# A change to a kernel

A Trainium2 kernel in Tile. Each change is traced through the code before it is run; then its result is given, and at the end why.

## The inputs

The reference program's inputs, by name, type and shape:

~~~text
L0_attn_x: float32 [4, 512, 256]
L0_attn_wq_codes: float32 [256, 2048]
L0_attn_wq_scales: float32 [8, 2048]
L0_attn_bq: float32 [2048]
L0_attn_wk_codes: float32 [256, 2048]
L0_attn_wk_scales: float32 [8, 2048]
L0_attn_bk: float32 [2048]
L0_attn_wv_codes: float32 [256, 2048]
L0_attn_wv_scales: float32 [8, 2048]
L0_attn_bv: float32 [2048]
L0_attn_wo_codes: float32 [2048, 256]
L0_attn_wo_scales: float32 [64, 256]
L0_attn_bo: float32 [256]
L0_ffn_router_w: float32 [64, 256]
L0_ffn_router_bias: float32 [64]
L0_ffn_gate_w: float32 [64, 64, 256]
L0_ffn_up_w: float32 [64, 64, 256]
L0_ffn_down_w: float32 [64, 256, 64]
L0_ffn_sh_gate_w: float32 [2, 256, 256]
L0_ffn_sh_up_w: float32 [2, 256, 256]
L0_ffn_sh_down_w: float32 [2, 256, 256]
~~~

## The kernel

This version passes the check below.

~~~python
from contextlib import ExitStack
from itertools import cycle
import concourse.bass as bass
import concourse.tile as tile
from concourse import mybir
from concourse.masks import make_identity
from concourse._compat import with_exitstack
F32 = mybir.dt.float32
FR = mybir.dt.float32r
BF = mybir.dt.bfloat16
U32 = mybir.dt.uint32
AF = mybir.ActivationFunctionType
ALU = mybir.AluOpType
AX = mybir.AxisListType
PSUM = bass.MemoryType.PSUM
DRAM = bass.MemoryType.DRAM
B, S, D = 4, 512, 256
H, HD = 16, 128
N = B * S
NT = N // 128
TB = S // 128
E, K, F, CAP = 64, 4, 64, 32
G = E // 4
NSLOT = E * CAP
XW = D + 2 * E
NEG = -3.0e38
ISQ = 1.0 / (HD ** 0.5)
EPS = 1e-5
XB, HB, WB, PB, TBUF, SH2, WE1, WE2, NSA = 3, 2, 2, 5, 3, 2, 7, 8, 2
@with_exitstack
def macaron_kernel(ctx, tc, x_in, cqk_in, sqk_in, cvo_in, svo_in, bqkv_in, rows_in, rw_in, gu_in, dn_in, sh_in, out):
    nc = tc.nc
    PE, ACT, DVE, POOL = nc.tensor, nc.scalar, nc.vector, nc.gpsimd
    const = ctx.enter_context(tc.tile_pool(name="const", bufs=1))
    common = ctx.enter_context(tc.tile_pool(name="common", bufs=1))
    psum = ctx.enter_context(tc.tile_pool(name="psum", bufs=1, space=PSUM))
    dram = ctx.enter_context(tc.tile_pool(name="dram", bufs=1, space=DRAM))
    NB = dict(pj=3, s=2, pt=2, av=1)
    def bank(tag):
        t = psum.tile([128, 512], F32, name=tag, tag=tag, bufs=NB[tag])
        return t
    def mm3(o, lh, ll, rh, rl, start, stop):
        PE.matmul(o, lhsT=lh, rhs=rh, start=start, stop=False)
        PE.matmul(o, lhsT=lh, rhs=rl, start=False, stop=False)
        PE.matmul(o, lhsT=ll, rhs=rh, start=False, stop=stop)
    xs = const.tile([128, NT, D], F32)
    xv = x_in.rearrange("b (i p) d -> p (b i) d", p=128)
    for t in range(TB):
        (nc.sync if t % 2 == 0 else nc.scalar).dma_start(xs[:, t, :], xv[:, t, :])
    rw = const.tile([128, 2, E], F32)
    nc.scalar.dma_start(rw, rw_in)
    rbias = const.tile([128, E], F32)
    nc.sync.dma_start(rbias, rows_in[0:1, 0:E].partition_broadcast(128))
    bqkv = const.tile([128, 3, H], F32)
    nc.sync.dma_start(bqkv, bqkv_in)
    obias = const.tile([128, D], F32)
    ident = const.tile([128, 128], F32)
    make_identity(nc, ident)
    mhalf = const.tile([128, TB], F32)
    POOL.memset(mhalf, -0.5)
    trif = const.tile([E, E], F32)
    POOL.memset(trif, 1.0)
    POOL.affine_select(out=trif, in_=trif, pattern=[[1, E]], compare_op=ALU.is_gt, fill=0.0, base=0, channel_multiplier=-1)
    rampr = const.tile([E, S], F32)
    POOL.iota(rampr, pattern=[[-1, S]], base=N, channel_multiplier=0, allow_small_or_imprecise_dtypes=True)
    t4 = const.tile([128, NT], F32)
    POOL.iota(t4, pattern=[[K * 128, NT]], base=0, channel_multiplier=K, allow_small_or_imprecise_dtypes=True)
    before = const.tile([E, E], BF)
    POOL.tensor_copy(before, trif)
    identb = const.tile([128, 128], BF)
    POOL.tensor_copy(identb, ident)
    mask4 = const.tile([128, 4], F32)
    POOL.memset(mask4, 1.0)
    POOL.affine_select(out=mask4, in_=mask4, pattern=[[-32, 4]], compare_op=ALU.is_ge, fill=0.0, base=0, channel_multiplier=1)
    POOL.affine_select(out=mask4, in_=mask4, pattern=[[32, 4]], compare_op=ALU.is_ge, fill=0.0, base=31, channel_multiplier=-1)
    shh = const.tile([128, 3072], FR)
    shl = const.tile([128, 3072], FR)
    xw_d = [dram.tile([N + 1, XW], F32, name=f"xw{f}") for f in range(2)]
    z_d = [dram.tile([N * K, D], F32, name=f"z{f}") for f in range(2)]
    wqk_d = dram.tile([H, 128, 1024], F32)
    wvo_d = dram.tile([H // 2, 2, 128, 1024], F32)
    rt = [dict(cnt=None, top=None) for f in range(2)]
    nx = {}
    def layernorm(b, key, ffn, tag="pj", own=None):
        mv = common.tile([128, TB, 2], F32, name="mv", bufs=2)
        rs = common.tile([128, TB], F32, name="rs", bufs=2)
        rstd = common.tile([128, TB], F32, name="rstd", bufs=2)
        for i in range(TB):
            st = common.tile([128, 6], F32, name="st", bufs=2)
            DVE.bn_stats(st, xs[:, b * TB + i, :])
            DVE.bn_aggr(mv[:, i, :], st)
        DVE.tensor_scalar(rs, mv[:, :, 1], EPS, None, ALU.add)
        POOL.tensor_tensor(rstd, rs, mhalf, ALU.pow)
        yield
        xn = common.tile([128, TB, D], F32, name="xn", bufs=2)
        for i in range(TB):
            DVE.tensor_scalar(xn[:, i, :], xs[:, b * TB + i, :], mv[:, i, 0:1], rstd[:, i:i + 1], ALU.subtract, ALU.mult)
        yield
        xh, xl = [own.tile([128, 2, S], FR, name=nm_ + "o") if own is not None else
                  common.tile([128, 2, S], FR, name=nm_, bufs=XB) for nm_ in ("xh", "xl")]
        xf = common.tile([128, 2, S], F32, name="xf", bufs=1) if ffn else None
        for c in range(2):
            p = bank(tag)
            for i in range(TB):
                PE.transpose(p[:, i * 128:(i + 1) * 128], xn[:, i, c * 128:(c + 1) * 128], ident)
            if ffn:
                ACT.copy(xf[:, c, :], p)
            ACT.copy(xh[:, c, :], p)
            if ffn:
                POOL.tensor_tensor(xl[:, c, :], xf[:, c, :], xh[:, c, :].bitcast(F32), ALU.subtract)
            else:
                DVE.tensor_tensor(xl[:, c, :], p, xh[:, c, :].bitcast(F32), ALU.subtract)
            yield
        nx[key] = (xn, xf, xh, xl)
    def routing(f, b, tag="pj"):
        R = rt[f]
        xn, xf, _, _ = nx[f, b]
        nc.sync.dma_start(
            xw_d[f][b * S:(b + 1) * S, 0:D].rearrange("(i p) d -> p i d", p=128), xn)
        lg = bank(tag)
        lg3 = lg[:, 0:TB * E].rearrange("p (i e) -> p i e", e=E)
        for i in range(TB):
            for c in range(2):
                PE.matmul(lg3[:, i, :], lhsT=xf[:, c, i * 128:(i + 1) * 128], rhs=rw[:, c, :],
                          start=c == 0, stop=c == 1)
        lb = common.tile([128, TB, E], F32, name="lb")
        DVE.tensor_tensor(lb, lg3, rbias[:, None, :].to_broadcast([128, TB, E]), ALU.add)
        mx = common.tile([128, TB], F32, name="mx")
        DVE.tensor_reduce(mx, lg3, AX.X, ALU.max)
        ex = common.tile([128, TB, E], F32, name="ex")
        DVE.tensor_tensor(ex, lg3, mx[:, :, None].to_broadcast([128, TB, E]), ALU.subtract)
        yield
        m8 = common.tile([128, TB, 8], F32, name="m8")
        for i in range(TB):
            DVE.max(m8[:, i, :], lb[:, i, :])
        POOL.memset(m8[:, :, K:8], NEG)
        mr = common.tile([128, TB, E], F32, name="mr")
        for i in range(TB):
            DVE.match_replace(mr[:, i, :], m8[:, i, :], lb[:, i, :], -3.3e38)
        sel = common.tile([128, TB, E], BF, name="sel")
        DVE.tensor_tensor(sel, lb, mr, ALU.not_equal)
        yield
        tp = psum.tile([128, 1024], BF, name="selp", tag=tag, bufs=NB[tag])
        for i in range(TB):
            PE.transpose(tp[0:E, i * 128:(i + 1) * 128], sel[:, i, :], identb)
        wk = common.tile([E, CAP + S], F32, name="wk")
        if R["top"] is None:
            POOL.memset(wk[:, 0:CAP], 0.0)
        else:
            DVE.tensor_copy(wk[:, 0:CAP], R["top"])
        DVE.scalar_tensor_tensor(wk[:, CAP:CAP + S], rampr, float(-b * S), tp[0:E, 0:S], ALU.add, ALU.mult)
        selt = common.tile([E, S], BF, name="selt")
        ACT.copy(selt, tp[0:E, 0:S])
        top = common.tile([E, CAP], F32, name="top", bufs=2)
        for r in range(CAP // 8):
            DVE.max(top[:, 8 * r:8 * r + 8], wk)
            if r < CAP // 8 - 1:
                DVE.match_replace(wk, top[:, 8 * r:8 * r + 8], wk, -1.0)
        R["top"] = top
        yield
        wd = common.tile([128, TB, 2, E], F32, name="wd")
        ACT.activation(ex, ex, AF.Exp)
        DVE.tensor_tensor(ex, ex, sel, ALU.mult)
        sm = common.tile([128, TB], F32, name="sm")
        DVE.tensor_reduce(sm, ex, AX.X, ALU.add)
        rsm = common.tile([128, TB], F32, name="rsm")
        DVE.reciprocal(rsm, sm)
        DVE.scalar_tensor_tensor(wd[:, :, 0, :], ex, 0.5, rsm[:, :, None].to_broadcast([128, TB, E]), ALU.mult, ALU.mult)
        kp = bank(tag)
        kp3 = kp[:, 0:TB * E].rearrange("p (i e) -> p i e", e=E)
        for i in range(TB):
            PE.matmul(kp3[:, i, :], lhsT=selt[:, i * 128:(i + 1) * 128], rhs=before, start=True, stop=True)
        DVE.tensor_tensor(wd[:, :, 1, :], kp3, t4[:, b * TB:(b + 1) * TB, None].to_broadcast([128, TB, E]), ALU.add)
        nc.sync.dma_start(
            xw_d[f][b * S:(b + 1) * S, D:XW].rearrange("(i p) e -> p i e", p=128),
            wd.rearrange("p i u e -> p i (u e)"))
        yield
    HS = S // 2
    def shared_ffn(f, b, tags=("pj",), eng=POOL):
        _, _, xh, xl = nx[f, b]
        tg = cycle(tags)
        for half in range(2):
            ts_ = slice(half * HS, half * HS + HS)
            hh = common.tile([128, 4, HS], FR, name="hh", bufs=HB)
            hl = common.tile([128, 4, HS], FR, name="hl", bufs=HB)
            for fc in range(4):
                gp = bank(next(tg))
                for base in (0, 1):
                    o = gp[:, base * HS:base * HS + HS]
                    for c in range(2):
                        sl = slice(base * 1024 + c * 512 + fc * 128, base * 1024 + c * 512 + fc * 128 + 128)
                        mm3(o, shh[:, sl], shl[:, sl], xh[:, c, ts_], xl[:, c, ts_], c == 0, c == 1)
                sg = common.tile([128, HS], F32, name="sg", bufs=2)
                ACT.activation(sg, gp[:, 0:HS], AF.Silu)
                hf = common.tile([128, HS], F32, name="hf", bufs=2)
                DVE.tensor_tensor(hf, sg, gp[:, HS:2 * HS], ALU.mult)
                ACT.copy(hh[:, fc, :], hf)
                eng.tensor_tensor(hl[:, fc, :], hf, hh[:, fc, :].bitcast(F32), ALU.subtract)
                yield
            op = bank(next(tg))
            for i in range(2):
                for fc in range(4):
                    sl = slice(i * 128, (i + 1) * 128)
                    ws = slice(2048 + fc * 256, 2048 + fc * 256 + 256)
                    mm3(op[:, i * D:i * D + D], hh[:, fc, sl], hl[:, fc, sl], shh[:, ws], shl[:, ws], fc == 0, fc == 3)
            t0 = b * TB + half * 2
            xt = xs[:, t0:t0 + 2, :]
            DVE.scalar_tensor_tensor(xt, op.rearrange("p (i d) -> p i d", i=2), 0.5, xt, ALU.mult, ALU.add)
            yield
    ZR = 512
    def clear(f, pool):
        zero = pool.tile([128, D], F32, name="zero")
        POOL.memset(zero, 0.0)
        for q in range(N * K // ZR):
            nc.sync.dma_start(
                z_d[f][q * ZR:(q + 1) * ZR, :].rearrange("(p r) d -> p r d", p=128),
                zero[:, None, :].to_broadcast([128, ZR // 128, D]))
            yield
    def experts(f, pool, wbufs):
        R = rt[f]
        tp = bank("pt")
        PE.transpose(tp[0:CAP, 0:E], R["top"], ident[0:E, 0:E])
        tki = pool.tile([128, G], U32, name="tki")
        tv = tp[0:CAP, 0:E].rearrange("c (g j) -> c j g", j=4)
        tk = pool.tile([128, G], F32, name="tk")
        for j in range(4):
            DVE.tensor_scalar(tk[32 * j:32 * j + 32, :], tv[:, j, :], 0.0, -1.0, ALU.max, ALU.mult)
        DVE.tensor_scalar(tki, tk, float(N), None, ALU.add)
        scat = []
        T = {}
        yield
        def take(g):
            wgu = pool.tile([128, 2, 4, 2 * F], F32, name="wgu", bufs=wbufs)
            nc.sync.dma_start(wgu, gu_in[g])
            if g % 2 == 0:
                wdn = pool.tile([128, 4, D], F32, name="wdn", bufs=(wbufs + 1) // 2)
                nc.sync.dma_start(wdn, dn_in[g // 2])
                T["dn"] = wdn
            wdn = T["dn"]
            xg = pool.tile([128, XW], F32, name="xg", bufs=6)
            POOL.indirect_dma_start(out=xg, out_offset=None, in_=xw_d[f],
                                    in_offset=bass.IndirectOffsetOnAxis(ap=tki[:, g:g + 1], axis=0))
            T[g] = [wgu, wdn, xg]
        def turn(g):
            xg = T[g][2]
            tp = bank("pt")
            for c in range(2):
                PE.transpose(tp[:, c * 128:(c + 1) * 128], xg[:, c * 128:(c + 1) * 128], ident)
            xgt = pool.tile([128, 2, 128], F32, name="xgt", bufs=3)
            ACT.copy(xgt.rearrange("p c s -> p (c s)"), tp[:, 0:256])
            T[g].append(xgt)
        def widen(g):
            wgu, _, xg, xgt = T[g]
            gu = bank("s")
            for c in range(2):
                for j in range(4):
                    PE.matmul(gu[32 * j:32 * j + 32, 0:2 * F], lhsT=xgt[:, c, 32 * j:32 * j + 32],
                              rhs=wgu[:, c, j, :], start=c == 0, stop=c == 1)
            sg = pool.tile([128, F], F32, name="esg", bufs=2)
            ACT.activation(sg, gu[:, 0:F], AF.Silu)
            if g % 2 == 0:
                T["h", g // 2] = pool.tile([128, 2, F], F32, name="eh", bufs=2)
            hi = DVE.tensor_tensor(T["h", g // 2][:, g % 2, :], sg, gu[:, F:2 * F], ALU.mult).ins
            with tc.issue_after(hi):
                wp = pool.tile([128, 2, 4], F32, name="wp", bufs=2)
                xv_ = xg[:, D:XW].rearrange("p (u e) -> p u e", u=2)[:, :, 4 * g:4 * g + 4]
                DVE.tensor_tensor(wp, xv_, mask4[:, None, :].to_broadcast([128, 2, 4]), ALU.mult)
                wsl = pool.tile([128, 2], F32, name="wsl", bufs=5)
                DVE.tensor_reduce(wsl, wp, AX.X, ALU.add)
                dst = pool.tile([128, 1], U32, name="dst", bufs=5)
                DVE.tensor_copy(dst, wsl[:, 1:2])
            T[g] += [wsl, dst]
        def narrow(g):
            _, wdn, _, _, wsl, dst = T.pop(g)
            hb = slice(64 * (g % 2), 64 * (g % 2) + 64)
            if g % 2 == 0:
                hp = bank("av")
                PE.transpose(hp[:, 0:128], T.pop(("h", g // 2)).rearrange("p u f -> p (u f)"), ident)
                ht = pool.tile([128, 128], F32, name="eht", bufs=2)
                ACT.copy(ht, hp[:, 0:128])
                T["ht"] = ht
            ht = T["ht"]
            yp = bank("pt")
            for j in range(4):
                PE.matmul(yp[32 * j:32 * j + 32, 0:D], lhsT=ht[hb, 32 * j:32 * j + 32], rhs=wdn[hb, j, :],
                          start=True, stop=True)
            ys = pool.tile([128, D], F32, name="ys", bufs=4)
            DVE.tensor_scalar(ys, yp[:, 0:D], wsl[:, 0:1], None, ALU.mult)
            ins = POOL.indirect_dma_start(out=z_d[f], out_offset=bass.IndirectOffsetOnAxis(ap=dst, axis=0),
                                          in_=ys, in_offset=None, bounds_check=N * K - 1, oob_is_err=False).ins
            for p in scat:
                tc.declare_no_dep(ins, p, reason="every result has a row of its own")
            scat.append(ins)
        for g in range(G + 6):
            for lag, fn in ((0, take), (3, turn), (4, widen), (6, narrow)):
                if 0 <= g - lag < G:
                    fn(g - lag)
            yield
    def combine(f, b, pool, tag, bufs, store):
        for i in range(TB):
            t = b * TB + i
            gz = pool.tile([128, K, D], F32, name="gz", tag=tag, bufs=bufs)
            nc.sync.dma_start(gz, z_d[f][t * 128 * K:(t + 1) * 128 * K, :].rearrange("(p k) d -> p k d", k=K))
            for k in range(K):
                DVE.tensor_tensor(xs[:, t, :], xs[:, t, :], gz[:, k, :], ALU.add)
            if store:
                nc.sync.dma_start(out[b, i * 128:(i + 1) * 128, :], xs[:, t, :])
            yield
    st_ = {}
    def product(codes, scales, factor=None):
        wc = wpools[0].tile([128, 512], F32, name="wc", bufs=2)
        nc.sync.dma_start(wc, codes)
        ws = wpools[0].tile([128, 512], F32, name="wsc", bufs=2)
        for q in range(4):
            nc.sync.dma_start(ws[32 * q:32 * q + 32, :], scales[q:q + 1, :].partition_broadcast(32))
        if factor is not None:
            POOL.tensor_scalar(ws[:, 0:256], ws[:, 0:256], factor, None, ALU.mult)
        POOL.tensor_tensor(wc, wc, ws, ALU.mult)
        return wc
    def split(w, hi, lo):
        ACT.copy(hi, w)
        POOL.tensor_tensor(lo, w, hi.bitcast(F32), ALU.subtract)
    def head_weights(b, h):
        wqk = wpools[h % 2].tile([128, 2, 2, 256], FR, name="wqk")
        flat = wqk.rearrange("p m u f -> p (m u f)").bitcast(F32)
        if b == 0:
            wc = product(cqk_in[h], sqk_in[h], ISQ)
            split(wc.rearrange("p (m f) -> p m f", m=2), wqk[:, :, 0, :], wqk[:, :, 1, :])
            nc.sync.dma_start(wqk_d[h], flat)
        else:
            nc.sync.dma_start(flat, wqk_d[h])
        st_[b, h, "w"] = wqk
        st_[b, h, "qk"] = [None, None]
    def pair_weights(b, pr):
        t = []
        for m, name in ((0, "wv"), (1, "wo")):
            w = wpools[pr % 2].tile([128, 2, 2, 256], FR, name=name)
            flat = w.rearrange("p u c f -> p (u c f)").bitcast(F32)
            if b == 0:
                wc = product(cvo_in[pr, m], svo_in[pr, m])
                split(wc, w[:, 0].rearrange("p c f -> p (c f)"), w[:, 1].rearrange("p c f -> p (c f)"))
                nc.sync.dma_start(wvo_d[pr, m], flat)
                if m == 1:
                    st_[pr, "wo"] = wc
            else:
                nc.sync.dma_start(flat, wvo_d[pr, m])
            t.append(w)
        st_[b, pr] = t
    def bias_out(pr):
        wc = st_.pop((pr, "wo"))
        bp = bank("pj")
        for h in range(2):
            bvb = common.tile([128, 128], F32, name="bvb", bufs=2)
            DVE.tensor_copy(bvb, bqkv[:, 2, 2 * pr + h:2 * pr + h + 1].to_broadcast([128, 128]))
            PE.matmul(bp[:, 0:D], lhsT=bvb, rhs=wc[:, h * 256:h * 256 + 256], start=h == 0, stop=h == 1)
        DVE.tensor_tensor(obias, obias, bp[:, 0:D], ALU.add)
    def project_v(b, pr, i2):
        _, _, xh, xl = nx["a", b]
        wv = st_[b, pr][0]
        if i2 == 0:
            st_[b, pr] += [at.tile([128, TB, 256], FR, name=nm_, bufs=2) for nm_ in ("vh", "vl")]
        vh, vl = st_[b, pr][2:4]
        p = bank("pj")
        for i in range(2):
            sl = slice((2 * i2 + i) * 128, (2 * i2 + i + 1) * 128)
            for c in range(2):
                mm3(p[:, i * 256:(i + 1) * 256], xh[:, c, sl], xl[:, c, sl],
                    wv[:, 0, c, :], wv[:, 1, c, :], c == 0, c == 1)
        vs = slice(2 * i2, 2 * i2 + 2)
        p3 = p.rearrange("p (i f) -> p i f", i=2)
        ACT.copy(vh[:, vs, :], p3)
        DVE.tensor_tensor(vl[:, vs, :], p3, vh[:, vs, :].bitcast(F32), ALU.subtract)
    def project_qk(b, h, m, at):
        _, _, xh, xl = nx["a", b]
        wqk = st_[b, h, "w"]
        p = bank("pj")
        for c in range(2):
            cs = slice(c * 128, c * 128 + 128)
            mm3(p, wqk[:, m, 0, cs], wqk[:, m, 1, cs], xh[:, c, :], xl[:, c, :], c == 0, c == 1)
        th = at.tile([128, S], FR, name=f"qkh{m}", bufs=2)
        tl = at.tile([128, S], FR, name=f"qkl{m}", bufs=2)
        bias = bqkv[:, m, h:h + 1]
        ACT.activation(th, p, AF.Identity, bias=bias)
        DVE.scalar_tensor_tensor(tl, p, bias, th.bitcast(F32), ALU.add, ALU.subtract)
        st_[b, h, "qk"][m] = (th, tl)
    def scores(u, j, at):
        b, h, hf_ = u
        (qh, ql), (kh, kl) = st_[b, h, "qk"]
        if j == 0:
            st_[u] = dict(p=[], sums=at.tile([128, 2], F32, name="sums", bufs=4),
                          rec=at.tile([128, 2], F32, name="rec", bufs=4))
        i = 2 * hf_ + j
        sl = slice(i * 128, (i + 1) * 128)
        sp = bank("s")
        mm3(sp, qh[:, sl], ql[:, sl], kh, kl, True, True)
        nm = at.tile([128, 1], F32, name="nm", bufs=4)
        DVE.tensor_reduce(nm, sp, AX.X, ALU.max, negate=True)
        p = at.tile([128, S], F32, name="p", bufs=PB)
        ACT.activation(p, sp, AF.Exp, bias=nm, accum_out=st_[u]["sums"][:, j:j + 1])
        st_[u]["p"].append(p)
    def turn_p(u, j, at):
        t = st_[u]
        pt = bank("pt")
        for c in range(2):
            for i in range(2):
                kc = 2 * j + c
                PE.transpose(pt[:, c * 256 + i * 128:c * 256 + (i + 1) * 128],
                             t["p"][i][:, kc * 128:(kc + 1) * 128], ident)
        th = at.tile([128, 2, 256], FR, name="pth", bufs=TBUF)
        tl = at.tile([128, 2, 256], FR, name="ptl", bufs=TBUF)
        pt3 = pt.rearrange("p (c q) -> p c q", c=2)
        ACT.copy(th, pt3)
        DVE.tensor_tensor(tl, pt3, th.bitcast(F32), ALU.subtract)
        t["pt", j] = (th, tl)
        if j == 1:
            DVE.reciprocal(t["rec"], t["sums"])
    def attend(u, j, at):
        b, h, hf_ = u
        t = st_[u]
        hs = slice((h % 2) * 128, (h % 2) * 128 + 128)
        _, _, vh, vl = st_[b, h // 2]
        th, tl = t["pt", j]
        if j == 0:
            t["av"] = bank("av")[:, 0:256]
        for c in range(2):
            kc = 2 * j + c
            mm3(t["av"], vh[:, kc, hs], vl[:, kc, hs], th[:, c, :], tl[:, c, :], kc == 0, kc == TB - 1)
        if j == 1:
            ah = at.tile([128, 256], FR, name="ah", bufs=2)
            al = at.tile([128, 256], FR, name="al", bufs=2)
            ACT.copy(ah, t["av"])
            DVE.tensor_tensor(al, t["av"], ah.bitcast(F32), ALU.subtract)
            t["a"] = (ah, al)
    def project_out(u, j):
        b, h, hf_ = u
        t = st_[u]
        ah, al = t["a"]
        wo = st_[b, h // 2][1]
        sl = slice(j * 128, (j + 1) * 128)
        op = bank("pj")[:, 0:D]
        mm3(op, ah[:, sl], al[:, sl], wo[:, 0, h % 2, :], wo[:, 1, h % 2, :], True, True)
        xt = xs[:, b * TB + 2 * hf_ + j, :]
        DVE.scalar_tensor_tensor(xt, op, t["rec"][:, j:j + 1], xt, ALU.mult, ALU.add)
        if j == 1:
            del st_[u]
    def chain(*gens):
        for g_ in gens:
            yield from g_
    def run(*gens):
        for g_ in gens:
            for _ in g_:
                pass
    def out_bias(b):
        xb = xs[:, b * TB:(b + 1) * TB, :]
        DVE.tensor_tensor(xb, xb, obias[:, None, :].to_broadcast([128, TB, D]), ALU.add)
        yield
    def lazy(fn, *args):
        yield from fn(*args)
    def weave(*gens):
        todo = sorted((((k + 0.5) / n, q) for q, (_, n) in enumerate(gens) for k in range(n)))
        for _, q in todo:
            next(gens[q][0], None)
            yield
        for g_, _ in gens:
            yield from g_
    c0 = ExitStack()
    wpools = [c0.enter_context(tc.tile_pool(name="weights0", bufs=1))]
    c1 = ExitStack()
    p1 = c1.enter_context(tc.tile_pool(name="ffn1", bufs=1))
    zrow = p1.tile([1, XW], F32, name="zrow", tag="xg", bufs=6)
    POOL.memset(zrow[:, 0:D + E], 0.0)
    POOL.memset(zrow[:, D + E:XW], float(N * K))
    shf = []
    for m in range(3):
        t = p1.tile([128, 1024], F32, name="shf", tag="wgu", bufs=WE1)
        nc.sync.dma_start(t, sh_in[:, m * 1024:(m + 1) * 1024])
        shf.append(t)
        if m == 0:
            nc.sync.dma_start(xs[:, TB:2 * TB, :], xv[:, TB:2 * TB, :])
    for b in range(2, B):
        nc.sync.dma_start(xs[:, b * TB:(b + 1) * TB, :], xv[:, b * TB:(b + 1) * TB, :])
    nc.sync.dma_start(obias, rows_in[0:1, E:E + D].partition_broadcast(128))
    for f in range(2):
        nc.sync.dma_start(xw_d[f][N:N + 1, :], zrow)
    def split_shared():
        for m in range(3):
            ms = slice(m * 1024, (m + 1) * 1024)
            ACT.copy(shh[:, ms], shf[m])
            POOL.tensor_tensor(shl[:, ms], shf[m], shh[:, ms].bitcast(F32), ALU.subtract)
            yield
    run(layernorm(0, (0, 0), True, "pt"))
    POOL.tensor_scalar(bqkv[:, 0, :], bqkv[:, 0, :], ISQ, None, ALU.mult)
    lns = chain(*[lazy(layernorm, b, (0, b), True, "pt", p1 if b == 3 else None) for b in range(1, B)])
    run(weave((lns, 4 * (B - 1)), (routing(0, 0, "s"), 4), (split_shared(), 3)))
    main = chain(*[lazy(routing, 0, b, "s") for b in range(1, B)])
    run(weave((main, 4 * (B - 1)), (chain(*[lazy(shared_ffn, 0, b, ("pj", "av", "pj")) for b in range(NSA)]), 10 * NSA),
              (clear(0, p1), 16)))
    run(weave((experts(0, p1, WE1), G + 7), (chain(*[lazy(shared_ffn, 0, b, ("pj",), DVE) for b in range(NSA, B - 1)]), 10 * (B - 1 - NSA))))
    run(combine(0, 0, p1, "wgu", WE1, False))
    head_weights(0, 0)
    pair_weights(0, 0)
    run(layernorm(0, ("a", 0), False, "pt"))
    run(shared_ffn(0, B - 1, ("pj",)))
    c1.close()
    wpools.append(c0.enter_context(tc.tile_pool(name="weights1", bufs=1)))
    c2 = ExitStack()
    at = c2.enter_context(tc.tile_pool(name="attn", bufs=1))
    heads = [(b, h) for b in range(B) for h in range(H)]
    bg = []
    def nsteps(first, last, gen, steps):
        bg.append([first, last, gen, steps, 0])
    for b in range(B):
        nsteps(max(16 * b, 16) - 1, max(16 * b, 16), lazy(out_bias, b), 1)
    nsteps(0, 9, chain(*[lazy(combine, 0, b, common, "gz", 1, False) for b in range(1, B)]), 12)
    nsteps(20, 30, lazy(clear, 1, at), 16)
    for b in range(1, B):
        nsteps(16 * b - 6, 16 * b - 3, lazy(layernorm, b, ("a", b), False), 4)
    for b in range(B - 1):
        e0 = 16 * (b + 1) + 2
        gens = [lazy(layernorm, b, (1, b), True), lazy(routing, 1, b)]
        n = 8
        if b < SH2:
            gens.append(lazy(shared_ffn, 1, b))
            n += 10
        nsteps(e0, e0 + 12, chain(*gens), n)
    def advance(it, frac):
        for e in bg:
            first, last, gen, steps, done = e
            if it < first:
                continue
            want = steps + 1 if it >= last else int((it + frac - first) / (last - first) * steps)
            while e[4] < want:
                e[4] += 1
                try:
                    next(gen)
                except StopIteration:
                    e[4] = 10 ** 9
    L = len(heads)
    units = [(b, h, q) for b, h in heads for q in range(2)]
    def ahead(n, s_):
        if n >= L:
            return
        b, h = heads[n]
        if s_ == 0:
            if n > 0:
                head_weights(b, h)
                if h % 2 == 0:
                    pair_weights(b, h // 2)
        if h % 2 == 0:
            if s_ < 2:
                project_qk(b, h, s_, at)
            else:
                project_v(b, h // 2, s_ - 2)
        elif s_ % 2 == 0:
            project_qk(b, h, s_ // 2, at)
        if b == 0 and h % 2 == 1 and s_ == 1:
            bias_out(h // 2)
    for s_ in range(4):
        ahead(0, s_)
    M = len(units)
    with tc.manual_schedule(engines={mybir.EngineType.PE}):
        for n in range(M + 3):
            for j in range(2):
                if n < M:
                    scores(units[n], j, at)
                if 0 <= n - 1 < M:
                    turn_p(units[n - 1], j, at)
                ahead(n // 2 + 1, 2 * (n % 2) + j)
                q = n - 1 if j == 1 else n - 2
                if 0 <= q < M:
                    attend(units[q], 1 - j, at)
                q = n - 2 if j == 1 else n - 3
                if 0 <= q < M:
                    project_out(units[q], 1 - j)
                advance(n // 2, (2 * (n % 2) + j) / 4)
    for e in bg:
        run(e[2])
    c2.close()
    c0.close()
    with ExitStack() as c3:
        p3 = c3.enter_context(tc.tile_pool(name="ffn2", bufs=1))
        run(layernorm(B - 1, (1, B - 1), True, "pt"), routing(1, B - 1, "s"))
        run(experts(1, p3, WE2))
        for b in range(SH2, B):
            run(shared_ffn(1, b, ("pj",)))
        for b in range(B):
            run(combine(1, b, p3, "wgu", WE2, True))
def kernel(**inputs):
    import numpy as np
    import concourse.bacc as bacc
    from concourse.bass_utils import run_bass_kernel_spmd
    a = {k: np.asarray(v) for k, v in inputs.items()}
    def heads(w):
        return w.reshape(2, -1, 8, 2, 128).transpose(2, 1, 3, 0, 4).reshape(8, -1, 512)
    def pairs(w):
        return w.reshape(2, -1, 8, 256).transpose(2, 1, 0, 3).reshape(8, -1, 512)
    def rows2(w):
        return w.reshape(8, 2, -1, 256).transpose(0, 2, 1, 3).reshape(8, -1, 512)
    def both(x, y):
        return np.stack([x, y], axis=1)
    def by_head(x, y):
        t = both(x, y)
        t = t.reshape(8, 2, -1, 2, 256).transpose(0, 3, 2, 1, 4)
        return t.reshape(16, -1, 512)
    qk = [by_head(*[heads(a[f"L0_attn_w{m}_{k}"]) for m in "qk"]) for k in ("codes", "scales")]
    vo = [both(pairs(a[f"L0_attn_wv_{k}"]), rows2(a[f"L0_attn_wo_{k}"])) for k in ("codes", "scales")]
    bq = np.stack([a[f"L0_attn_b{m}"].reshape(H, HD).T for m in "qkv"], axis=1)
    rows = np.concatenate([a["L0_ffn_router_bias"], a["L0_attn_bo"]])[None, :]
    rw = a["L0_ffn_router_w"].T.reshape(2, 128, E).transpose(1, 0, 2)
    gu = np.stack([a["L0_ffn_gate_w"], a["L0_ffn_up_w"]], axis=1)
    gu = gu.reshape(G, 4, 2, F, 2, 128).transpose(0, 5, 4, 1, 2, 3).reshape(G, 128, 2, 4, 2 * F)
    dn = a["L0_ffn_down_w"].reshape(G // 2, 2, 4, D, F).transpose(0, 1, 4, 2, 3).reshape(G // 2, 128, 4, D)
    def dmaj(w):
        return w.reshape(512, D).T.reshape(2, 128, 512).transpose(1, 0, 2).reshape(128, 1024)
    shd = a["L0_ffn_sh_down_w"].transpose(0, 2, 1).reshape(4, 128, D).transpose(1, 0, 2).reshape(128, 1024)
    sh = np.concatenate([dmaj(a["L0_ffn_sh_gate_w"]), dmaj(a["L0_ffn_sh_up_w"]), shd], axis=1)
    arrays = dict(
        x=a["L0_attn_x"],
        cqk=qk[0], sqk=qk[1], cvo=vo[0], svo=vo[1],
        bqkv=bq, rows=rows, rw=rw, gu=gu, dn=dn, sh=sh,
    )
    nc = bacc.Bacc("TRN2", target_bir_lowering=False, num_devices=1)
    ins, args = {}, []
    for name, v in arrays.items():
        v = np.ascontiguousarray(v)
        ins[f"in_{name}"] = v
        args.append(nc.dram_tensor(f"in_{name}", v.shape, mybir.dt.from_np(v.dtype), kind="ExternalInput").ap())
    args.append(nc.dram_tensor("out_0", (B, S, D), F32, kind="ExternalOutput").ap())
    with tile.TileContext(nc) as tc:
        macaron_kernel(tc, *args)
    r = run_bass_kernel_spmd(nc, [ins], core_ids=[0])
    return r.results[0]["out_0"]
~~~

## The check

Each version is built for the chip and then run in the instruction-level simulator with its race detector on. The run must end, and the outputs must be finite and agree with the reference within bounds. A version can fail by a data race, a semaphore race, a deadlock, NaN or inf, wrong values, a read of memory that it has not written, or a refusal by the build. The simulator fills memory that was never written with NaN and refuses most reads of bytes that still belong to an earlier tile. Tile gives a tile its slot at its first write; tiles of one tag take their slots in the order in which the code first writes them, while other ready work may be reordered; a deadlock over slots is found when the kernel is built. The race detector takes semaphore waits and drains, with what follows from them, as order. Queue order serves between TensorE's matmuls and transposes, except in the row-tile case below; on another engine it does not order a compute instruction's write after an earlier compute instruction's read, whatever the distance. It also counts as data races, when nothing orders them, two engines on one PSUM bank and 32-partition quadrant, reads included; two matmuls from different row tiles of one tiling mode into one bank and quadrant; and two Pool instructions in which different Q7 cores both read or both write the same 16 partitions, the cores being counted from each operand's start partition. A wait on an engine's compute instruction covers its earlier compute instructions. Most reads of SBUF or PSUM bytes last written under another tensor's name are refused, padding included.

## Change 1, to the kernel above

~~~diff
--- before.py
+++ after.py
@@ -58,15 +58,20 @@
     make_identity(nc, ident)
     mhalf = const.tile([128, TB], F32)
     POOL.memset(mhalf, -0.5)
-    trif = const.tile([E, E], F32)
-    POOL.memset(trif, 1.0)
-    POOL.affine_select(out=trif, in_=trif, pattern=[[1, E]], compare_op=ALU.is_gt, fill=0.0, base=0, channel_multiplier=-1)
-    rampr = const.tile([E, S], F32)
-    POOL.iota(rampr, pattern=[[-1, S]], base=N, channel_multiplier=0, allow_small_or_imprecise_dtypes=True)
+    rampr = const.tile([128, S // 2], F32)
+    for h in range(2):
+        POOL.iota(rampr[E * h:E * h + E, :], pattern=[[-1, S // 2]], base=N - h * S // 2, channel_multiplier=0,
+                  allow_small_or_imprecise_dtypes=True)
     t4 = const.tile([128, NT], F32)
     POOL.iota(t4, pattern=[[K * 128, NT]], base=0, channel_multiplier=K, allow_small_or_imprecise_dtypes=True)
-    before = const.tile([E, E], BF)
-    POOL.tensor_copy(before, trif)
+    bef = const.tile([128, 2 * E], F32)
+    POOL.memset(bef, 0.0)
+    for h in range(2):
+        blk = bef[E * h:E * h + E, E * h:E * h + E]
+        POOL.memset(blk, 1.0)
+        POOL.affine_select(out=blk, in_=blk, pattern=[[1, E]], compare_op=ALU.is_gt, fill=0.0, base=0, channel_multiplier=-1)
+    before = const.tile([128, 2 * E], BF)
+    POOL.tensor_copy(before, bef)
     identb = const.tile([128, 128], BF)
     POOL.tensor_copy(identb, ident)
     mask4 = const.tile([128, 4], F32)
@@ -91,10 +96,12 @@
             DVE.bn_aggr(mv[:, i, :], st)
         DVE.tensor_scalar(rs, mv[:, :, 1], EPS, None, ALU.add)
         POOL.tensor_tensor(rstd, rs, mhalf, ALU.pow)
+        nmr = common.tile([128, TB], F32, name="nmr", bufs=2)
+        DVE.scalar_tensor_tensor(nmr, mv[:, :, 0], -1.0, rstd, ALU.mult, ALU.mult)
         yield
         xn = common.tile([128, TB, D], F32, name="xn", bufs=2)
         for i in range(TB):
-            DVE.tensor_scalar(xn[:, i, :], xs[:, b * TB + i, :], mv[:, i, 0:1], rstd[:, i:i + 1], ALU.subtract, ALU.mult)
+            ACT.activation(xn[:, i, :], xs[:, b * TB + i, :], AF.Identity, bias=nmr[:, i:i + 1], scale=rstd[:, i:i + 1])
         yield
         xh, xl = [own.tile([128, 2, S], FR, name=nm_ + "o") if own is not None else
                   common.tile([128, 2, S], FR, name=nm_, bufs=XB) for nm_ in ("xh", "xl")]
@@ -137,21 +144,22 @@
         mr = common.tile([128, TB, E], F32, name="mr")
         for i in range(TB):
             DVE.match_replace(mr[:, i, :], m8[:, i, :], lb[:, i, :], -3.3e38)
-        sel = common.tile([128, TB, E], BF, name="sel")
-        DVE.tensor_tensor(sel, lb, mr, ALU.not_equal)
+        sel = common.tile([128, 2, 2, E], BF, name="sel")
+        halves = "p (h j) e -> p j h e"
+        DVE.tensor_tensor(sel, lb.rearrange(halves, h=2), mr.rearrange(halves, h=2), ALU.not_equal)
         yield
         tp = psum.tile([128, 1024], BF, name="selp", tag=tag, bufs=NB[tag])
-        for i in range(TB):
-            PE.transpose(tp[0:E, i * 128:(i + 1) * 128], sel[:, i, :], identb)
-        wk = common.tile([E, CAP + S], F32, name="wk")
+        for j in range(2):
+            PE.transpose(tp[:, j * 128:(j + 1) * 128], sel[:, j].rearrange("p h e -> p (h e)"), identb)
+        wk = common.tile([128, CAP + S // 2], F32, name="wk")
         if R["top"] is None:
             POOL.memset(wk[:, 0:CAP], 0.0)
         else:
             DVE.tensor_copy(wk[:, 0:CAP], R["top"])
-        DVE.scalar_tensor_tensor(wk[:, CAP:CAP + S], rampr, float(-b * S), tp[0:E, 0:S], ALU.add, ALU.mult)
-        selt = common.tile([E, S], BF, name="selt")
-        ACT.copy(selt, tp[0:E, 0:S])
-        top = common.tile([E, CAP], F32, name="top", bufs=2)
+        DVE.scalar_tensor_tensor(wk[:, CAP:], rampr, float(-b * S), tp[:, 0:S // 2], ALU.add, ALU.mult)
+        selt = common.tile([128, S // 2], BF, name="selt")
+        ACT.copy(selt, tp[:, 0:S // 2])
+        top = common.tile([128, CAP], F32, name="top", bufs=2)
         for r in range(CAP // 8):
             DVE.max(top[:, 8 * r:8 * r + 8], wk)
             if r < CAP // 8 - 1:
@@ -160,17 +168,19 @@
         yield
         wd = common.tile([128, TB, 2, E], F32, name="wd")
         ACT.activation(ex, ex, AF.Exp)
-        DVE.tensor_tensor(ex, ex, sel, ALU.mult)
+        POOL.tensor_tensor(ex.rearrange(halves, h=2), ex.rearrange(halves, h=2), sel, ALU.mult)
         sm = common.tile([128, TB], F32, name="sm")
         DVE.tensor_reduce(sm, ex, AX.X, ALU.add)
         rsm = common.tile([128, TB], F32, name="rsm")
         DVE.reciprocal(rsm, sm)
-        DVE.scalar_tensor_tensor(wd[:, :, 0, :], ex, 0.5, rsm[:, :, None].to_broadcast([128, TB, E]), ALU.mult, ALU.mult)
+        DVE.tensor_scalar(rsm, rsm, 0.5, None, ALU.mult)
+        POOL.tensor_tensor(wd[:, :, 0, :], ex, rsm[:, :, None].to_broadcast([128, TB, E]), ALU.mult)
         kp = bank(tag)
-        kp3 = kp[:, 0:TB * E].rearrange("p (i e) -> p i e", e=E)
-        for i in range(TB):
-            PE.matmul(kp3[:, i, :], lhsT=selt[:, i * 128:(i + 1) * 128], rhs=before, start=True, stop=True)
-        DVE.tensor_tensor(wd[:, :, 1, :], kp3, t4[:, b * TB:(b + 1) * TB, None].to_broadcast([128, TB, E]), ALU.add)
+        for j in range(2):
+            PE.matmul(kp[:, j * 128:(j + 1) * 128], lhsT=selt[:, j * 128:(j + 1) * 128], rhs=before, start=True, stop=True)
+        DVE.tensor_tensor(wd[:, :, 1, :].rearrange(halves, h=2), kp[:, 0:TB * E].rearrange("p (j h e) -> p j h e", j=2, h=2),
+                          t4[:, b * TB:(b + 1) * TB].rearrange("p (h j) -> p j h", h=2)[:, :, :, None].to_broadcast([128, 2, 2, E]),
+                          ALU.add)
         nc.sync.dma_start(
             xw_d[f][b * S:(b + 1) * S, D:XW].rearrange("(i p) e -> p i e", p=128),
             wd.rearrange("p i u e -> p i (u e)"))
@@ -219,7 +229,17 @@
     def experts(f, pool, wbufs):
         R = rt[f]
         tp = bank("pt")
-        PE.transpose(tp[0:CAP, 0:E], R["top"], ident[0:E, 0:E])
+        PE.matmul(tp[0:E, 0:CAP], lhsT=ident[:, E:2 * E], rhs=R["top"], start=True, stop=True)
+        both = pool.tile([E, 2 * CAP], F32, name="both")
+        DVE.tensor_copy(both[:, 0:CAP], R["top"][0:E, :])
+        DVE.tensor_copy(both[:, CAP:], tp[0:E, 0:CAP])
+        first = pool.tile([E, CAP], F32, name="first")
+        for r in range(CAP // 8):
+            DVE.max(first[:, 8 * r:8 * r + 8], both)
+            if r < CAP // 8 - 1:
+                DVE.match_replace(both, first[:, 8 * r:8 * r + 8], both, -1.0)
+        tp = bank("pt")
+        PE.transpose(tp[0:CAP, 0:E], first, ident[0:E, 0:E])
         tki = pool.tile([128, G], U32, name="tki")
         tv = tp[0:CAP, 0:E].rearrange("c (g j) -> c j g", j=4)
         tk = pool.tile([128, G], F32, name="tk")
~~~

### Trace

1. The hunks, in order.
- Constants: `rampr` becomes [128, 256], written by two iotas at partitions 0 and 64. `bef` [128, 128] is block-diagonal and is copied to `before` in BF.
- `layernorm`: new tile `nmr`; `xn` is now written by ACT with pointer `bias` and `scale`.
- `routing`, first part: `sel` is [p, j, h, e]; two transposes fill all 128 partitions of `selp`; `wk` is [128, 288], `selt` [128, 256], `top` [128, 32].
- `routing`, second part: two multiplies move to POOL; `kp` is written by two matmuls of 128 columns; the `wd[:, :, 1, :]` add uses permuted views.
- `experts`: a new matmul into a "pt" bank, tiles `both` and `first`, a merge, then a second "pt" bank.

2. Ramp values. `N - h * S // 2` parses as N - ((h*S)//2): 2048 for h=0, 1792 for h=1. Tile index i = 2h + j under "(h j)". The transpose of `sel[:, j]` ([128, (h e)]) gives partition h*64+e and column j*128+p. The token within the batch is (2h+j)*128+p = 256h + col. The key is N - 256h - col - bS = N - token, the same key as before. For b=3, h=1, col=255 the key is 2048-256-255-1536 = 1, still above the 0 of unselected entries.

3. `bef`. `POOL.memset(bef, 0.0)` writes every byte, then each block is set to 1. Does `affine_select` on `blk` at partition 64 count the channel from the operand's start or from partition 0? The Trainium skill does not say. If relative, the test col - ch > 0 gives a strict triangle in both blocks. If absolute, col - 64 - e is never positive and block 1 is all zero, so every selected expert of tiles 2 and 3 gets rank 0 and results collide in `z_d`. The check states that Pool cores are counted from each operand's start partition, and the instruction carries a start address and a channel count, which points to the relative reading. This stays a residual risk of wrong values.

4. Pool against Pool. For h=0, memset and select cover partitions 0-63 with cores 0-3 counted from the start. For h=1, `memset(blk)` starts at 64, so cores 0-3 write partitions 64-127, whereas the full `memset(bef)` wrote those with cores 4-7. These two write overlapping bytes, a write-after-write that Tile tracks. The h=1 select reads and rewrites what the h=1 memset wrote. `POOL.tensor_copy(before, bef)` reads what the select wrote, a read-after-write.

5. The harder pairs are those without shared bytes. The check counts two Pool instructions in which different cores both write, or both read, the same 16 partitions. The h=1 iota writes partitions 64-79 through core 0, and so on. Its neighbours are `POOL.memset(mhalf, -0.5)`, the h=0 iota and the `t4` iota; the 128-partition ones write 64-79 through core 4, in different tensors. Does the passing kernel hold such offset Pool operands? The `ws[32*q:...]` writes are DMAs; `trif`, `rampr`, `wk` and `zrow` start at partition 0; `m8`, `mask4`, `product` and `split` span 128 from 0. So this change brings the first Pool operands that start away from partition 0.

6. Ordering of those pairs. `rampr[64:128]` and `t4` share no bytes, so the data tracking by access history yields no edge between them. Queue order gives nothing: the Trainium skill, "GPSIMD Engine Reference", states that each core starts the next Pool instruction when its own share ends and that consecutive Pool instructions are no barrier. A wait on a Pool compute instruction covers the earlier compute ones, but between the h=1 iota and the `t4` iota no data dependency calls for one. Whether Tile adds a wait for this core-crossing case is not in the printed lines. If it does not, the pair is the case the check names: core 0 and core 4 both write partitions 64-79 unordered. If the rule needs shared bytes, the `memset(bef)`/`memset(blk)` pair is the case, and it is closed by the tracked write-after-write. A detector rule covering read-read pairs suggests it goes by partitions and not bytes; Tile is, however, built to serialise known hazards of this kind, as it does for PSUM banks.

7. `layernorm`. `nmr` = -mean*rstd; ACT computes rstd*x + nmr, an fp32 fma, equal to the old value up to rounding. Both pointers are [128,1] fp32 in SBUF. `nmr` is written whole before the reads; bufs=2 matches `rstd`. The later write to `xs` after ACT's read is a tracked dependency.

8. `sel` and transposes. Views are [128,2,2,64], three free dims. `sel[:, j]` is contiguous in (h e), 128 columns. The BF transpose outputs start at columns 0 and 128, even and aligned. DVE and ACT both read `tp`, one tile, which the bank tracker serialises. `scalar_tensor_tensor` has one PSUM input; all operands start at partition 0.

9. Top lists. Each partition (h, e) keeps its 32 largest keys over batches. The 32 earliest tokens of expert e lie in the union of the two lists. In `experts`, out[m, n] = sum_k ident[k, 64+m]*top[k, n] = top[64+m, n]. Keys up to 2048 pass exactly through an fp32 matmul with a 0/1 operand; K=128, M=64, output partitions 0-63. `both` is written in full by two copies. Lists may hold zeros; `ALU.max` with 0.0 leaves them at 0, which maps to row N, the zero row. Positive keys are unique across halves, so the merge is exact.

10. "pt" slots, bufs=2. The first `tp` is released after the DVE copy; the second depends on `first`, which follows that copy. No cycle arises.

11. POOL multiplies. `ex` is f32 in SBUF, `sel` BF in SBUF, `rsm` a broadcast; no PSUM operand, all starting at partition 0. In-place views match element for element, with ex[i=2h+j] against sel[j,h]. A mixed f32/bf16 input and a four-dim pattern on Pool are not ruled on by the Trainium skill; the ordinary elementwise path computes in fp32. The factor 0.5 moves into `rsm`.

12. Ranks. kp[p, j*128 + h'*64+e'] = sum over (h,e) of selt[(h e), j*128+p]*before[(h e),(h' e')], the count of selected e < e' in tile 2h'+j. The `t4` view [p, j, h] picks i = 2h+j, as does the `wd` view. Each matmul has `start=True, stop=True` on its own columns, so clearing bits loses nothing.

13. Space per partition: `rampr` -1024 B, `bef` +256, `before` +128, `wk` -1024, `selt` -512, `nmr` +64, `both` and `first` +384. The total shrinks.

14. Weighing. The index arithmetic closes everywhere. Open are the offset Pool instructions: the h=1 iota, memset and select at partition 64 beside 128-partition Pool writes with no data edge (step 6), then the channel base of the select (step 3), then legality of the Pool operands. The shared-byte pairs are closed by tracked dependencies, and the riskiest access, the select on `bef[64:128, 64:128]`, is ordered before `POOL.tensor_copy(before, bef)` by its read-after-write. A pass is forecast, with a Pool race as the main alternative.

Verdict before the run: it passes the check (chance of passing: 62 in 100).

### Result

The version passed the check.

## Why change 1 passed

A near version failed with a data race:

~~~text
PsumBankConflict: PSUM bank conflict (core 0): PE WRITE(s_356) and the earlier PE WRITE(s_356) both use PSUM bank 2, partitions 0-31, and nothing orders them: the earlier instruction is PE instruction #79 and engine PE is only synchronized with PE instructions through #58. PSUM collision: two Tensor Engine matmuls from different row tiles (stationary operands at SBUF partitions 0 and 64, tiling mode 64x128) write the same PSUM bank quadrant (partitions 0-127 and 0-127) without ordering. The PE array runs different row tiles of one tiling mode concurrently; on trn2 this is NRT error 1004 (PSUM_COLLISION) at 4 or more fp32 columns per matmul and silently wrong sums at 1-2 columns.
[cut]
~~~

From that version to this one:

~~~diff
--- before.py
+++ after.py
@@ -65,10 +65,11 @@
     t4 = const.tile([128, NT], F32)
     POOL.iota(t4, pattern=[[K * 128, NT]], base=0, channel_multiplier=K, allow_small_or_imprecise_dtypes=True)
-    bef = const.tile([128, E], F32)
-    POOL.memset(bef, 1.0)
+    bef = const.tile([128, 2 * E], F32)
+    POOL.memset(bef, 0.0)
     for h in range(2):
-        POOL.affine_select(out=bef[E * h:E * h + E, :], in_=bef[E * h:E * h + E, :], pattern=[[1, E]],
-                           compare_op=ALU.is_gt, fill=0.0, base=0, channel_multiplier=-1)
-    before = const.tile([128, E], BF)
+        blk = bef[E * h:E * h + E, E * h:E * h + E]
+        POOL.memset(blk, 1.0)
+        POOL.affine_select(out=blk, in_=blk, pattern=[[1, E]], compare_op=ALU.is_gt, fill=0.0, base=0, channel_multiplier=-1)
+    before = const.tile([128, 2 * E], BF)
     POOL.tensor_copy(before, bef)
     identb = const.tile([128, 128], BF)
@@ -176,9 +177,9 @@
         POOL.tensor_tensor(wd[:, :, 0, :], ex, rsm[:, :, None].to_broadcast([128, TB, E]), ALU.mult)
         kp = bank(tag)
-        kp3 = kp[:, 0:TB * E].rearrange("p (i e) -> p i e", e=E)
-        for i in range(TB):
-            hs, j = slice(i // 2 * E, i // 2 * E + E), i % 2
-            PE.matmul(kp3[:, i, :], lhsT=selt[hs, j * 128:(j + 1) * 128], rhs=before[hs, :], start=True, stop=True)
-        DVE.tensor_tensor(wd[:, :, 1, :], kp3, t4[:, b * TB:(b + 1) * TB, None].to_broadcast([128, TB, E]), ALU.add)
+        for j in range(2):
+            PE.matmul(kp[:, j * 128:(j + 1) * 128], lhsT=selt[:, j * 128:(j + 1) * 128], rhs=before, start=True, stop=True)
+        DVE.tensor_tensor(wd[:, :, 1, :].rearrange(halves, h=2), kp[:, 0:TB * E].rearrange("p (j h e) -> p j h e", j=2, h=2),
+                          t4[:, b * TB:(b + 1) * TB].rearrange("p (h j) -> p j h", h=2)[:, :, :, None].to_broadcast([128, 2, 2, E]),
+                          ALU.add)
         nc.sync.dma_start(
             xw_d[f][b * S:(b + 1) * S, D:XW].rearrange("(i p) e -> p i e", p=128),
~~~

The most fragile place is the rank matmul into `kp`. `selt` now holds half h=0 on partitions 0-63 and half h=1 on 64-127. The near version sliced it as `lhsT=selt[hs, ...]`, `rhs=before[hs, :]`. Trips i=0,1 contracted over partitions 0-63 and trips i=2,3 over 64-127, all four into one `kp` bank. The message reports this pattern: stationary operands at partitions 0 and 64, tiling mode 64x128, one bank of tag "s". The part shown prints no source line, but no other matmul into a bank of tag "s" contracts over 64 partitions, so the pair is one trip of i=0,1 and one of i=2,3.

The message and the check state the rule: queue order does not cover two matmuls from different row tiles of one tiling mode writing one bank and quadrant. The Trainium skill, "PSUM — Partial Sum Buffer", agrees and reports error 1004 on trn2.

The line that keeps this version right is `PE.matmul(kp[:, j * 128:(j + 1) * 128], lhsT=selt[:, j * 128:(j + 1) * 128], rhs=before, ...)`. Both trips contract over all 128 partitions from partition 0, one row tile. The zero off-diagonal blocks from `POOL.memset(bef, 0.0)` keep the halves apart.

`narrow` slices with `hb` but is safe: `hb` is fixed per g, and each g takes its own `yp` tile. The near version also ran `affine_select` from partition 64 and was stopped at the PE conflict. A run on a chip: not run.

The trace in hindsight. One clause is too broad: step 6 says that Tile serialises known hazards "as it does for PSUM banks", but Tile gives two TensorE writes to one bank of one tile queue order only, as the near version shows. Step 12 covered the matmul that holds and derived the ranks correctly, but closed it on values and written-bits alone. It never asked about row tiles, the fault of the near version, and step 14 named the select on `bef[64:128, 64:128]` as the riskiest access.

Steps 3, 6 and 11 rested on unprinted behaviour or a guess. The pass settles them for the build and the simulator: the select counts channels from the operand's start (otherwise tokens of tiles 2 and 3 would share one `z_d` row for four results), no Pool pair was reported as a race, and the mixed-dtype Pool multiply was accepted. What orders or exempts the h=1 iota is not shown; on a chip it is not run.

To carry over. When a change stacks two halves of an operand at partitions 0 and 64, check the start partition and the contraction length of every matmul that writes one PSUM tile. Matmuls whose `lhsT` slices start at different partitions are different row tiles, and if they are of one tiling mode, queue order does not separate them within a bank and quadrant.
